# A change to a kernel

A Trainium2 kernel in raw Bass. Each change is traced through the code before it is run; then its result is given, and at the end why.

## The inputs

From the reference program:

~~~python
kernel_name = 'mk_decoder_postln_d1_seqx_r8_54f13d'
~~~

The reference program's inputs, by name, type and shape:

~~~text
x: float32 [32, 56, 128]
ctx_1024: float32 [32, 1500, 128]
L0_attn_W_in: float32 [128, 128]
L0_attn_b_in: float32 [128]
L0_attn_W_qkva: float32 [2048, 128]
L0_attn_b_qkva: float32 [2048]
L0_attn_W_y: float32 [128, 512]
L0_attn_b_y: float32 [128]
L0_attn_W_out: float32 [128, 128]
L0_attn_b_out: float32 [128]
L0_attn_h0_re: float32 [8, 32, 32]
L0_attn_h0_im: float32 [8, 32, 32]
L0_xattn_Wq: float32 [128, 128]
L0_xattn_Wk: float32 [128, 128]
L0_xattn_Wv: float32 [128, 128]
L0_xattn_Wo: float32 [128, 128]
L0_ffn_attn_mask: bool [512, 512]
L0_ffn_Wg: float32 [128, 16]
L0_ffn_Wq: float32 [16, 128, 64]
L0_ffn_bq: float32 [16, 64]
L0_ffn_Wkv: float32 [16, 128, 128]
L0_ffn_bkv: float32 [16, 128]
L0_ffn_Wo: float32 [16, 64, 128]
L0_ffn_bo: float32 [128]
L0_ffn_ln_g: float32 [128]
L0_ffn_ln_b: float32 [128]
~~~

## The kernel

This version passes the check below. Parts that the changes do not touch are left out, as marked.

~~~python
from contextlib import ExitStack
import numpy as np
import concourse.bass as bass
from concourse import mybir
F32 = mybir.dt.float32
F32R = mybir.dt.float32r
ACT = mybir.ActivationFunctionType
ALU = mybir.AluOpType
AX = mybir.AxisListType
BATCH, TIME, DM = 32, 56, 128
HEADS, DH = 8, 32
PAIRS = HEADS // 2
TP = 64
GB = 4
GROUPS = BATCH // GB
PB = PAIRS * GB
GT = GB * TIME
# ... lines 18 to 33 left out
def spread(ap, axis, count):
    ap = ap.unsqueeze(axis)
    shape = list(ap.shape)
    shape[axis] = count
    return ap.broadcast_to(shape)
class Chain:
    def __init__(self, eng, sem, base):
        self.eng, self.sem, self.base, self.n = eng, sem, base, 0
# ... lines 42 to 46 left out
FILLS = [(0, "VB", 0), (0, "VB", 1), (1, "VB", 2), (1, "VB", 3), (1, "Z", 0), (2, "QB", 0), (2, "QB", 1),
         (3, "QB", 2), (3, "QB", 3), (3, "U", 0), (4, "VA", 0), (4, "VA", 1), (5, "VA", 2), (5, "VA", 3),
         (5, "A", 0), (5, "A", 1), (6, "QA", 0), (6, "QA", 1), (6, "O", 0), (6, "O", 1), (7, "QA", 2), (7, "QA", 3)]
RING = {(kind, k): i % 2 for i, (_, kind, k) in enumerate(FILLS)}
# ... lines 51 to 57 stand in the diff
    HALF = PAIRS // 2
    HB = HALF * GB
    LAST = GROUPS - 1
    with ExitStack() as ctx:
        def sb(name, shape):
            return ctx.enter_context(nc.sbuf_tensor("m_" + name, shape, F32))
        def sem(name):
            return ctx.enter_context(nc.semaphore("m_" + name))
# ... lines 66 to 70 left out
        bcol = sb("bcol", [128, 2])
        wv, bv = sb("wv", [128, 512]), sb("bv", [128, 512])
# ... lines 73 to 76 left out
        uT = sb("uT", [128, GB, TP])
        uS = sb("uS", [128, GB, SLOTS, 32])
        ag = sb("ag", [128, 2, 8, TP])
        mag, root = sb("mag", [128, 8 * TP]), sb("root", [128, 8 * TP])
        qk = sb("qk", [128, 4, PAIRS, GB, TP])
# ... lines 82 to 87 left out
        gd = sb("gd", [128, 3, PAIRS, GB, TP])
# ... lines 89 to 95 left out
        v1 = sb("v1", [128, GB * 2, 512])
        sm = sb("sm", [128, 2, 2, GB, 2, TP])
        ysb = sb("ysb", [128, PAIRS, GB, 2, TIME])
        z2 = sb("z2", [128, GT])
# ... lines 100 to 103 left out
        s_x, s_ident, s_front, s_load = sem("x_loaded"), sem("ident_loaded"), sem("front_loaded"), sem("rest_loaded")
# ... lines 105 to 107 left out
        s_pfill, s_pevac = sem("fills_for_act"), sem("fills_read_by_act")
        s_vfill, s_vevac = sem("fills_for_dve"), sem("fills_read_by_dve")
        s_silu, s_us = sem("silu_ready"), sem("slot_u_ready")
        s_sq, s_mag, s_root, s_inv, s_rho = sem("squares"), sem("mag2_ready"), sem("root_ready"), sem("inv_ready"), sem("rho_ready")
        s_pp, s_gates = sem("phases_ready"), sem("gates_ready")
# ... lines 113 to 118 stand in the diff
        s_dve, s_pool = sem("dve_chain"), sem("pool_chain")
        s_bout = sem("bout_added")
        s_pads, s_h0pad, s_signs, s_h0sign = sem("pads_set"), sem("h0_zeroed"), sem("signs_set"), sem("h0_signed")
        s_stats = sem("stats_ready")
        s_ln, s_root1, s_x1 = sem("ln_chain"), sem("rstd_root"), sem("x1_ready")
# ... lines 124 to 129 stand in the diff
            ahead = {"VB": 0, "QB": 1, "VA": 1, "U": 2, "A": 2, "QA": 2}[kind]
# ... lines 131 to 138 stand in the diff
            for _, other, j in FILLS:
                if (other, j) == (kind, k):
                    return fills_before(g, dve) + n
                n += (other in TO_DVE) == dve and has(other, g)
        def ahead_index(kind, g, k):
            dve = kind in TO_DVE
            return sum((other in TO_DVE) == dve for other, _, _ in AHEAD[:AHEAD.index((kind, g, k))])
        def silu_index(g, kind):
# ... lines 147 to 160 stand in the diff
            x_v = io["x"].rearrange("(j two) t d -> (two t) j d", two=2)
            sp.dma_start(x1[:, 0:4, :], x_v[:, 0:4, :]).then_inc(s_x0, 16)
            sp.dma_start(win[:], io["w_inT"]).then_inc(s_front, 16)
            sp.dma_start(bcol[:], io["b_col"]).then_inc(s_front, 16)
            sp.dma_start(wgate[:], io["w_gate"]).then_inc(s_front, 16)
            sp.dma_start(bgate[:], io["b_gate"]).then_inc(s_front, 16)
            sp.dma_start(wqk[:], io["w_qk"]).then_inc(s_load, 16)
            sp.dma_start(bqk[:], io["b_qk"]).then_inc(s_load, 16)
            sp.dma_start(wv[:], io["w_v"]).then_inc(s_load, 16)
            sp.dma_start(bv[:], io["b_v"].partition_broadcast(128)).then_inc(s_load, 16)
            sp.dma_start(mask[:], io["mask"]).then_inc(s_load, 16)
# ... lines 172 to 178 left out
            def spread_gates(j, half):
                for hh in range(2):
                    for odd in range(2):
                        for r in range(2):
                            rows = slice(64 * hh + 32 * r, 64 * hh + 32 * r + 32)
                            sp.dma_start(gd[rows, :, 2 * half + odd, :, :].rearrange("p g b t -> p g (b t)"),
                                         gx[64 * hh + 32 * odd:64 * hh + 32 * odd + 32, :, GB * half:GB * half + GB, :].rearrange(
                                             "p g b t -> p g (b t)")).then_inc(s_exp[half], 16)
            def spread_group(j):
                sp.wait_ge(s_gates, j + 1)
                sp.wait_ge(s_rho, j + 1)
                for half in range(2):
                    sp.wait_ge(s_h0, 2 * j + half - 1) if not (isinstance(j, int) and j == 0) else None
# ... lines 192 to 196 left out
        def _(pe):
            held = {0: None, 1: None}
            def fill(kind, g, k, index, bank):
                if held[bank] is not None:
                    pe.wait_ge(*held[bank])
                out = pb[bank]
                if kind == "U":
                    pe.matmul(out[:, 0:GT], win[:], xT[:, bass.ds(g * GT, GT)], start=True, stop=True).then_inc(s_pfill, 1)
                if kind == "A":
                    for c in range(2):
                        m = pe.matmul(out[:, c * GT:(c + 1) * GT], wgate[:, k, c, :], uT[:, :, 0:TIME], start=(c == 0), stop=(c == 1),
                                      skip_group_check=True)
                    m.then_inc(s_pfill, 1)
                if kind in ("QA", "QB"):
                    for c in range(2):
                        m = pe.matmul(out[:, c * GT:(c + 1) * GT], wqk[:, k, 2 * (kind == "QB") + c, :], uT[:, :, 0:TIME],
                                      start=(c == 0), stop=(c == 1), skip_group_check=True)
                    m.then_inc(s_pfill, 1)
                if kind in ("VA", "VB"):
                    cols = slice(256 * (kind == "VB"), 256 * (kind == "VB") + 256)
# ... lines 217 to 223 stand in the diff
                                      start=(i == 0), stop=(i == 2 * PAIRS - 1))
                    m.then_inc(s_pfill, 1)
                if kind == "O":
                    pe.matmul(out[0:ROWS, 0:DM], z2[:, k * ROWS:(k + 1) * ROWS], wout[:], start=True, stop=True).then_inc(s_vfill, 1)
                held[bank] = (s_vevac, index + 1) if kind in TO_DVE else (s_pevac, 2 * index + 2)
            def scores(step):
                pair, tile = step // 2, step % 2
                for b in range(GB):
                    pbi = pair * GB + b
                    for hh in range(2):
                        rows = slice(64 * hh, 64 * hh + 64)
                        bank = pb[2 + hh][:, :].rearrange("p (b v t) -> p b v t", b=GB, v=2)
                        for q in range(4):
                            slot, prt = 4 * tile + q, slice(32 * q, 32 * q + 32)
                            if slot < 6:
                                h = HALVES[slot]
                                out = bank[prt, b, :, :].rearrange("p v (n two h) -> p v n two h", two=2, h=h)[:, :, :, 1, :]
                                lhs = kl[rows, slot, pbi, :] if h > 1 else kv[rows, pbi, 0:TP:2]
                                rhs = ql[rows, slot, :, pbi, :].rearrange("p v (n h) -> p v n h", h=h)
                            else:
                                d = slice(32 * (slot - 6), 32 * (slot - 6) + 32)
                                out, lhs, rhs = bank[prt, b, :, d], kv[rows, pbi, d], qv[rows, :, pbi, d]
                            m = pe.matmul(out, lhs, rhs, start=True, stop=True, skip_group_check=True)
                m.then_inc(s_S, 1)
            def mix(g, step):
                pair, tile = step // 2, step % 2
                pe.wait_ge(s_mask, 8 * g + step + 2)
                for b in range(GB):
                    for hh in range(2):
                        u = 2 * pair + hh
                        m = pe.matmul(pb[4 + pair][64 * hh:64 * hh + 64, b * 2 * TIME:(b + 1) * 2 * TIME].rearrange("p (v t) -> p v t", v=2),
                                      v1[:, 2 * b + tile, 64 * u:64 * u + 64], sm[:, step % 2, hh, b, :, 0:TIME],
                                      start=False, stop=True, skip_group_check=True)
                m.then_inc(s_Y, 1)
            def initial(g, half):
                pe.wait_ge(s_lev, 2 * g + half + 1)
                pe.wait_ge(s_klev, 2 * g + half + 1)
                if not isfirst(g):
                    pe.wait_ge(s_yev, 4 * g - 2 + 2 * half)
                for pair in range(HALF * half, HALF * half + HALF):
                    m = pe.matmul(pb[4 + pair][:, 0:2 * GT].rearrange("p (b v t) -> p b v t", b=GB, v=2)[:, :, 0, :], h0[:, pair, :],
                                  qf[:, pair, :, 0:TIME], start=True, stop=True, skip_group_check=True)
                m.then_inc(s_h0, 1)
            def body(g):
                initial(g, 0)
# ... lines 269 to 278 stand in the diff
                    if step + 1 < 8:
                        scores(step + 1)
                    for at, kind, k in FILLS:
                        if at != step or not has(kind, g):
                            continue
                        if kind == "Z":
                            pe.wait_ge(s_yev, 4 * g)
                        if (kind, k) == ("VA", 0):
                            pe.wait_ge(s_us, 8 * g + 16)
                        if (kind, k) == ("A", 0):
                            pe.wait_ge(s_silu, silu_index(g, "U") + 1)
                        if (kind, k) == ("O", 0):
                            pe.wait_ge(s_silu, silu_index(g, "Z") + 1)
                        fill(kind, g + 2 if kind == "U" else g, k, fill_index(g, kind, k), RING[kind, k])
            pe.wait_ge(s_ident, 16)
            pe.wait_ge(s_x0, 16)
            for j in range(TILES):
# ... lines 296 to 300 left out
                if j == 3:
                    pe.wait_ge(s_front, 64)
                    pe.wait_ge(s_xt, 1)
                    fill("U", 0, 0, 0, 0)
            pe.wait_ge(s_silu, 1)
            pe.wait_ge(s_xt, 4)
            for i, (kind, g, k) in enumerate(AHEAD):
                if i == 0:
                    continue
                if (kind, g, k) == ("QA", 0, 0):
                    pe.wait_ge(s_signs, 4)
                if (kind, k) == ("VA", 0):
                    pe.wait_ge(s_load, 144)
                    pe.wait_ge(s_us, 8)
                if (kind, g, k) == ("A", 1, 0):
                    pe.wait_ge(s_silu, 2)
                fill(kind, g, k, ahead_index(kind, g, k), i % 2)
            pe.wait_ge(s_h0sign, 2)
            body(0)
            with pe.Fori(1, GROUPS - 2) as g:
                for i, k in ((0, 2), (1, 3)):
                    held[i] = (s_pevac, 2 * fills_before(g, False) - 2 + 2 * i)
                body(g)
            for i in range(2):
                held[i] = (s_pevac, 2 * fills_before(GROUPS - 2, False) - 2 + 2 * i)
            body(GROUPS - 2)
            body(LAST)
            pe.wait_ge(s_yev, 4 * GROUPS)
# ... lines 329 to 335 stand in the diff
                t = pe.transpose(pb[4 + j // 4][:, (j % 4) * ROWS:(j % 4 + 1) * ROWS], x1[:, j, :], ident[0:ROWS, 0:ROWS])
                if j % 4 == 3:
                    t.then_inc(s_x1T_ps, 1)
        @block.scalar
        def _(act):
# ... lines 341 to 343 left out
            act.dma_start(bout[:], io["b_out"].partition_broadcast(128)).then_inc(s_load, 16)
            act.dma_start(wout[:], io["w_outT"]).then_inc(s_load, 16)
            act.dma_start(wy[:], io["w_yT"]).then_inc(s_load, 16)
            act.dma_start(keep["hmask"][:], io["hmask"]).then_inc(s_load, 16)
            def silu(idx, count, bank, bias):
                act.wait_ge(s_pfill, count + 1)
                if not (isinstance(idx, int) and idx == 0):
                    act.wait_ge(s_silu, idx)
                act.activation(silu_a[:], bank[:, 0:GT], ACT.Sigmoid, bias=bias).then_inc(s_pevac, 1)
                act.activation(silu_b[:], bank[:, 0:GT], ACT.Identity, bias=bias).then_inc(s_pevac, 1)
            def read(kind, g, k, index, bank):
# ... lines 355 to 361 stand in the diff
                        pair = HALF * (kind == "QB") + c
                        i = act.activation(qk[:, k, pair, :, 0:TIME], src, ACT.Identity,
                                           bias=bqk[:, 4 * k + pair:4 * k + pair + 1])
                    i.then_inc(s_pevac, 1)
            def slot_tokens(g, idx):
                act.wait_ge(s_silu, idx + 1)
                for slot in range(SLOTS):
# ... lines 369 to 374 left out
                    act.activation(dst, src, ACT.Copy).then_inc(s_us, 1)
            def squares(g, gates_read):
                act.wait_ge(s_pevac, gates_read)
                for r in range(2):
                    act.activation(sq[:, r, :], ag[:, r, :, :].rearrange("p c t -> p (c t)"), ACT.Square).then_inc(s_sq, 1)
            def roots(g):
                act.wait_ge(s_mag, g + 1)
                act.activation(root[:], mag[:], ACT.Sqrt).then_inc(s_root, 1)
            def y_out(g, pair):
# ... lines 384 to 394 stand in the diff
                    for k in range(4):
                        read("QB", g + 1, k, fill_index(g, "QB", k), RING["QB", k])
# ... lines 397 to 402 stand in the diff
                    for k in range(2):
                        read("A", g + 2, k, fill_index(g, "A", k), RING["A", k])
                    act.wait_ge(s_gates, g + 2)
                    act.wait_ge(s_rho, g + 2)
                    squares(g + 2, 2 * fill_index(g, "A", 1) + 2)
# ... lines 408 to 410 left out
                    for k in range(4):
                        read("QA", g + 2, k, fill_index(g, "QA", k), RING["QA", k])
                y_out(g, 3)
            for i, (kind, g, k) in enumerate(AHEAD):
                index = ahead_index(kind, g, k)
                if kind == "U":
                    act.wait_ge(s_front, 64)
                    silu(g, index, pb[i % 2], bcol[:, 0:1])
# ... lines 419 to 425 stand in the diff
                        act.wait_ge(s_pp, 1)
                    if (kind, g, k) == ("QA", 1, 0):
                        act.wait_ge(s_qv, 1)
                        act.wait_ge(s_kv, 1)
                    read(kind, g, k, index, i % 2)
                if (kind, k) == ("A", 1):
                    act.wait_ge(s_gates, g) if g else None
                    act.wait_ge(s_rho, g) if g else None
                    squares(g, 2 * index + 2)
                    roots(g)
            body(0)
            with act.Fori(1, GROUPS - 2) as g:
                body(g)
            body(GROUPS - 2)
            body(LAST)
            silu(15, fills_before(LAST, False) + 1, pb[0], bcol[:, 1:2])
            act.wait_ge(s_ln, TILES + 1)
            act.activation(rstd[:], rstd[:], ACT.Sqrt).then_inc(s_root1, 1)
        @block.gpsimd
        def _(pool):
            pool.memset(uT[:], 0.0).then_inc(s_pads, 1)
# ... lines 447 to 449 left out
            def silu(count, out):
                pool.wait_ge(s_pevac, 2 * count + 2)
                pool.tensor_tensor(out, silu_a[:].rearrange("p (b t) -> p b t", b=GB),
                                   silu_b[:].rearrange("p (b t) -> p b t", b=GB), ALU.mult).then_inc(s_silu, 1)
            def half_of(a, half):
                return a[:, HALF * half:HALF * half + HALF].rearrange("p a b t -> p (a b t)")
            def rho(g, base):
                c = Chain(pool, s_pool, base)
                pool.wait_ge(s_inv, g + 1)
                if not isfirst(g):
# ... lines 460 to 465 left out
            def turn_k(g, half, base):
# ... lines 467 to 469 left out
                pool.wait_ge(s_pevac, qk_read(g, half))
# ... lines 471 to 474 left out
                if not isfirst(g):
                    pool.wait_ge(s_S, 8 * g - 4 + 4 * half)
                pool.tensor_tensor(kv[:, HB * half:HB * half + HB].rearrange("p c t -> p (c t)"), ka, kb, ALU.add).then_inc(s_kv, 1)
                return c.n
            def levels_k(g, half, base):
# ... lines 480 to 483 left out
                for h in HALVES[::-1][1:]:
                    slot = HALVES.index(h)
# ... lines 486 to 493 left out
                    else:
                        c.step(pool.tensor_tensor(ko, ks, sv[:, :, 0, :], ALU.mult))
                        c.wait()
                        total = rk[:].rearrange("p (n two h) -> p n two h", two=2, h=h)[:, :, 1, h - 1]
                        c.step(pool.tensor_tensor(sv[:, :, 0, :], sv[:, :, 0, :], spread(total, 2, h), ALU.mult))
# ... lines 499 to 504 stand in the diff
                w = wqk[:, kind].rearrange("p a (hh r d) -> p a hh r d", hh=2, r=2)[:, :, :, 1, :]
                pool.tensor_scalar(w, w, -1.0, None, ALU.mult).then_inc(s_signs, 1)
# ... lines 507 to 509 left out
            h0im = h0[:].rearrange("p a (hh r e) -> p a hh r e", hh=2, r=2)[:, :, :, 1, :]
            pool.tensor_scalar(h0im, h0im, sign, None, ALU.mult).then_inc(s_h0sign, 1)
            pool.tensor_scalar(wy[:, 1, :, :], wy[:, 1, :, :], sign, None, ALU.mult).then_inc(s_h0sign, 1)
# ... lines 513 to 518 stand in the diff
            n += rho(1, n)
            pool.wait_ge(s_load, 16 * 9)
            pool.wait_ge(s_xt_ps, 4)
            pool.tensor_tensor(x1[:], x1[:], spread(bout[0:ROWS, :], 1, TILES), ALU.add).then_inc(s_bout, 1)
            START, STEPS = n, 2 * (2 + 12) + 1
            def body(g):
# ... lines 525 to 532 stand in the diff
                    pool.wait_ge(s_us, 8 * g + 16)
                    silu(fill_index(g, "U", 0), uT[:, :, 0:TIME])
# ... lines 535 to 540 stand in the diff
            with pool.Fori(1, GROUPS - 2) as g:
# ... lines 542 to 548 stand in the diff
            dve.memset(psum[:, 1024:2048], 0.0).then_inc(s_mask, 1)
            def cmul_split(c, t, out0, out1):
                c.step(dve.tensor_tensor(out0, t[0][0], t[1][1], ALU.subtract))
                c.step(dve.tensor_tensor(out1, t[0][1], t[1][0], ALU.add))
            def squares(g):
                dve.wait_ge(s_sq, 2 * g + 2)
                if not isfirst(g):
                    dve.wait_ge(s_rho, g)
                dve.tensor_tensor(mag[:], sq[:, 0, :], sq[:, 1, :], ALU.add).then_inc(s_mag, 1)
            def gates_1(c, g):
                dve.wait_ge(s_root, g + 1)
                c.step(dve.tensor_scalar(den[:], mag[:], 1.0, None, ALU.add))
                c.wait()
                c.step(dve.tensor_tensor(inv[:], root[:], den[:], ALU.mult))
                c.wait()
                c.step(dve.reciprocal(third[:], inv[:]))
                c.wait()
                dve.tensor_tensor(inv[:], third[:], den[:], ALU.mult).then_inc(s_inv, 1)
                dve.wait_ge(s_inv, g + 1)
                t = tmp[:, 1, 0:8 * TP]
                c.step(dve.tensor_tensor(t, inv[:], inv[:], ALU.mult))
                c.wait()
                c.step(dve.tensor_tensor(t, t, mag[:], ALU.mult))
                c.wait()
                c.step(dve.tensor_scalar(t, t, -0.5, 1.5, ALU.mult, ALU.add))
                c.wait()
                c.step(dve.tensor_tensor(inv[:], inv[:], t, ALU.mult))
                c.wait()
                dve.tensor_tensor(pp[:].rearrange("p r c t -> p r (c t)"), ag[:].rearrange("p r c t -> p r (c t)"),
                                  spread(inv[:], 1, 2), ALU.mult).then_inc(s_pp, 1)
            def eighths(t):
                return t.rearrange("p r c (n j) -> p r (c n) j", j=8)
            def gates_2(c, g):
                run, one = eighths(gx[:, 1:3]), eighths(pp[:])
                dve.wait_ge(s_pp, g + 1)
                if not isfirst(g):
# ... lines 585 to 589 left out
                for j in range(1, 8):
                    c.step(dve.tensor_tensor(ta, run[:, :, :, j - 1], spread(one[:, 0, :, j], 1, 2), ALU.mult))
                    c.step(dve.tensor_tensor(tb, run[:, :, :, j - 1], spread(one[:, 1, :, j], 1, 2), ALU.mult))
# ... lines 593 to 595 left out
            def gates_3(c, g):
# ... lines 597 to 601 left out
                for n in range(1, 8):
                    c.step(dve.tensor_tensor(ta, bp[:, :, :, n - 1], spread(run[:, 0, :, n - 1, 7], 1, 2), ALU.mult))
                    c.step(dve.tensor_tensor(tb, bp[:, :, :, n - 1], spread(run[:, 1, :, n - 1, 7], 1, 2), ALU.mult))
                    c.wait()
                    cmul_split(c, ((ta[:, 0], ta[:, 1]), (tb[:, 0], tb[:, 1])), bp[:, 0, :, n], bp[:, 1, :, n])
                    c.wait()
                run, b = eighths(gx[:, 1:3]), bp[:].rearrange("p r c n -> p r (c n)")
                ta = tmp[:, :, 0:512].rearrange("p r (m j) -> p r m j", j=8)
                tb = tmp[:, :, 512:1024].rearrange("p r (m j) -> p r m j", j=8)
                for r in range(2):
                    c.step(dve.tensor_tensor(ta[:, r], run[:, r], spread(b[:, 0], 2, 8), ALU.mult))
                    c.step(dve.tensor_tensor(tb[:, r], run[:, r], spread(b[:, 1], 2, 8), ALU.mult))
# ... lines 614 to 616 left out
                dve.tensor_tensor(run[:, 1], ta[:, 1], tb[:, 0], ALU.add).then_inc(s_gates, 1)
            def turn_q(c, g, half):
                k = 2 * g + half
                dve.wait_ge(s_exp[half], 128 * g + 128)
                if not (isfirst(g) and half == 0):
                    dve.wait_ge(s_klev, k)
                pre = gd[:, 0, HALF * half:HALF * half + HALF].rearrange("p a b t -> p (a b t)")
                two = suf[:].rearrange("p (n two) -> p n two", two=2)
                dve.tensor_copy(rk[:], pre).then_inc(s_rk, 1)
                dve.tensor_copy(two[:, :, 0], pre.rearrange("p (n two) -> p n two", two=2)[:, :, 1]).then_inc(s_rk, 1)
                dve.memset(two[:, :, 1], 1.0).then_inc(s_rk, 1)
                dve.wait_ge(s_pevac, qk_read(g, half))
                dve.wait_ge(s_gates, g + 1 + (half == 1 and not isfinal(g)))
                q = qk[:, 0:2, HALF * half:HALF * half + HALF].rearrange("p k a b t -> p k (a b t)")
                cr, ci = (gd[:, i, HALF * half:HALF * half + HALF].rearrange("p a b t -> p (a b t)") for i in (1, 2))
                ta, tb = (tmp[:, i].rearrange("p (v x) -> p v x", v=2) for i in range(2))
                out = qv[:, :, HB * half:HB * half + HB].rearrange("p v c t -> p v (c t)")
                c.step(dve.tensor_tensor(ta, q, spread(cr, 1, 2), ALU.mult))
                c.step(dve.tensor_tensor(tb, q, spread(ci, 1, 2), ALU.mult))
                c.wait()
                if not isfirst(g):
                    dve.wait_ge(s_S, 8 * g - 4 + 4 * half)
                dve.tensor_tensor(out[:, 0], ta[:, 0], tb[:, 1], ALU.subtract).then_inc(s_turn, 1)
                dve.tensor_tensor(out[:, 1], ta[:, 1], tb[:, 0], ALU.add).then_inc(s_qv, 1)
            def levels(c, g, half, sizes):
                pre = gd[:, 0, HALF * half:HALF * half + HALF].rearrange("p a b t -> p (a b t)")
                if sizes[0] == 1:
                    dve.wait_ge(s_rk, 3 * (2 * g + half) + 3)
                    dve.wait_ge(s_turn, 2 * g + half + 1)
                    dve.wait_ge(s_qv, 2 * g + half + 1)
                for h in sizes:
                    slot = HALVES.index(h)
                    pv = pre.rearrange("p (n two h) -> p n two h", two=2, h=h)
                    for v in range(2):
                        qs = qv[:, v, HB * half:HB * half + HB].rearrange("p c (n two h) -> p (c n) two h", two=2, h=h)[:, :, 1, :]
                        qo = ql[:, slot, v, HB * half:HB * half + HB].rearrange("p c (n h) -> p (c n) h", h=h)
                        c.step(dve.tensor_tensor(qo, qs, pv[:, :, 1, :], ALU.mult))
                    c.wait()
                    c.step(dve.tensor_tensor(pv[:, :, 1, :], pv[:, :, 1, :], spread(pv[:, :, 0, h - 1], 2, h), ALU.mult))
# ... lines 656 to 666 stand in the diff
                    dve.wait_ge(s_Y, 8 * g + step - 1)
                dve.tensor_tensor(sm[:, step % 2].rearrange("p u b v t -> p (u b v) t"),
# ... lines 669 to 674 stand in the diff
                    dve.wait_ge(s_vfill, index + tl + 1)
                    dve.tensor_tensor(tokens, pb[banks[tl]][0:ROWS, 0:DM], tokens, ALU.add).then_inc(s_vevac, 1)
                    dve.wait_ge(s_vevac, index + tl + 1)
                    dve.bn_stats(stats[:, row, :].rearrange("p a d -> p (a d)"), tokens).then_inc(s_stats, 1)
# ... lines 679 to 681 left out
            c = Chain(dve, s_dve, 0)
            squares(0)
# ... lines 684 to 736 stand in the diff
            STEPS = body(0, START)
            with dve.Fori(1, GROUPS - 2) as g:
                body(g, START + STEPS * g)
# ... lines 740 to 746 stand in the diff
            dve.wait_ge(s_ln, TILES)
            dve.tensor_scalar(rstd[:], mv[:, :, 1], EPS, None, ALU.add).then_inc(s_ln, 1)
# ... lines 749 to 756 left out
def cross(nc, io, keep, late, psum, pb):
# ... lines 758 to 761 left out
    with ExitStack() as ctx:
        def sb(name, shape, dt=F32):
            return ctx.enter_context(nc.sbuf_tensor("x_" + name, shape, dt))
        def sem(name):
            return ctx.enter_context(nc.semaphore("x_" + name))
# ... lines 767 to 795 left out
        def _(sp):
            for dst, src in ((wq, "xq3"), (wk, "xk"), (wvx, "xv"), (wo, "xo")):
                sp.dma_start(dst[:], io[src]).then_inc(s_w, 16)
            def context(m, par):
                sp.dma_start(raw[par][:], io["ctx"][m].rearrange("(p k) d -> p k d", k=KT_N) if isinstance(m, int) else
                             io["ctx"][bass.ds(m, 1)].rearrange("a (p k) d -> p (a k) d", k=KT_N)).then_inc(s_ctx[par], 16)
            def stack(par):
                for part, half in enumerate((khi, khi, klo)):
                    for q in range(QN):
                        sp.dma_start(k3[par][32 * part:32 * part + 32, q, :].bitcast(F32), half[par][32 * q:32 * q + 32, :].bitcast(F32)).then_inc(s_k3[par], 16)
# ... lines 806 to 814 left out
                sp.dma_start(dst, src).then_inc(late["sem"], 16)
# ... lines 816 to 830 left out
            sp.wait_ge(late["sem"], 16 * len(late["loads"]))
        @block.tensor
        def _(pe):
# ... lines 834 to 842 left out
            def transposes(m, par, c, f):
                if c == 0:
                    pe.wait_ge(s_ctx[par], 16 * (m // 2 + 1) if isinstance(m, int) else 8 * (m - par) + 16)
# ... lines 846 to 863 left out
            def piece(n, par, k, f, has_v, has_tk):
                if k < 3 and has_v:
                    vals(1 - par, k, f)
                elif k >= 3 and has_tk:
# ... lines 868 to 899 left out
            def batch(n, par, first, has_v, has_tk):
# ... lines 901 to 903 left out
                for k in range(KT_N):
# ... lines 905 to 913 left out
                    if k == 2 and par == 0 and not first:
                        out_proj((n - 1) // 2 if isinstance(n, int) else pair_of[0] - 1)
                    if k >= 1:
                        if k == 1:
                            pe.wait_ge(s_read, 2 + (sfill(n) - 6 if not (isinstance(n, int) and n == 0) else 9))
# ... lines 919 to 931 left out
        def _(act):
            act.sem_inc(s_act, 2)
            for f in range(16):
                q, c = f // 4, f % 4
                act.wait_ge(s_qf, f + 1)
                act.activation(qr[:, q, c * 4 * ROWS:(c + 1) * 4 * ROWS], pb[f % 4][0:96, 0:4 * ROWS], ACT.Copy).then_inc(s_qhi, 1)
            def k_hi(par, c, f, bank):
                act.wait_ge(s_stage, f + 1)
                act.activation(khi[par][:, c * CH:(c + 1) * CH], bank[:, 0:CH], ACT.Copy).then_inc(s_khi, 1)
# ... lines 941 to 963 left out
        def _(dve):
# ... lines 965 to 974 left out
            def blocks(n, par):
                src = qr[:, :, bass.ds(n * TIME, TIME)].bitcast(F32)
                dve.tensor_tensor(qbd[par][:], spread(src, 2, HQ),
                                  keep["hmask"][0:96, 0:HQ].unsqueeze(1).unsqueeze(3).broadcast_to([96, QN, HQ, TIME]), ALU.mult).then_inc(s_qbd, 1)
            def t_read(par, c, f, bank):
                dve.wait_ge(s_stage, f + 1)
                dve.tensor_copy(ctxT[par][:, c * CH:(c + 1) * CH], bank[:, 0:CH]).then_inc(s_read, 1)
            def k_lo(par, c, f, bank, khis):
                dve.wait_ge(s_khi, khis)
                dve.tensor_tensor(klo[par][:, c * CH:(c + 1) * CH], bank[:, 0:CH],
                                  khi[par][:, c * CH:(c + 1) * CH].bitcast(F32), ALU.subtract).then_inc(s_read, 1)
            def v_read(par, c, f, bank):
                dve.wait_ge(s_stage, f + 1)
                dve.tensor_copy(vx[par][:, 4 * c:4 * c + 4, :], bank[0:KP, :].rearrange("p (t d) -> p t d", t=4)).then_inc(s_read, 1)
            def tk(m, par, f, p):
                for k, what in enumerate(("T0", "T1", "K0", "T2", "K1", "K2")):
                    c, bank = int(what[1]), bank_stage[(p + k) % 2]
                    if what[0] == "T":
                        t_read(par, c, f + k, bank)
                    else:
                        k_lo(par, c, f + k, bank, 3 * m + c + 1)
# ... lines 996 to 1014 left out
            def residual(i):
                row = bass.ds(i, 1)
                dve.wait_ge(s_out, i + 1)
                dve.tensor_tensor(x1[:, row, :].rearrange("p a d -> p (a d)"), pb[7][0:ROWS, 0:DM],
                                  x1[:, row, :].rearrange("p a d -> p (a d)"), ALU.add).then_inc(s_res, 1)
                dve.wait_ge(s_res, i + 1)
                dve.bn_stats(stats[:, row, :].rearrange("p a d -> p (a d)"), x1[:, row, :].rearrange("p a d -> p (a d)")).then_inc(s_stats, 1)
            def pair(i, last):
                batch(2 * i, 0, True, not last, i)
                if not (isinstance(i, int) and i == 0):
                    residual(i - 1)
# ... lines 1026 to 1030 left out
            residual(TILES - 1)
# ... lines 1032 to 1035 left out
            dve.tensor_scalar(rstd[:], mv[:, :, 1], EPS, None, ALU.add).then_inc(s_ln, 1)
# ... lines 1037 to 1041 left out
def experts(nc, io, keep, late, psum, pb):
# ... lines 1043 to 1045 left out
    with ExitStack() as ctx:
        def sb(name, shape, dt=F32):
            return ctx.enter_context(nc.sbuf_tensor("e_" + name, shape, dt))
        def sem(name):
            return ctx.enter_context(nc.semaphore("e_" + name))
# ... lines 1051 to 1082 left out
        s_y_ps, s_var, s_root, s_res, s_outn, s_fin = (sem(n) for n in ("scattered", "variance", "root", "residual", "out_normed", "out_stored"))
# ... lines 1084 to 1181 left out
        def _(dve):
# ... lines 1183 to 1191 left out
            dve.tensor_tensor(lg[:], L, spread(red[:], 2, EX), ALU.subtract).then_inc(s_sub, 1)
            dve.wait_ge(s_exp, 1)
            c.step(dve.tensor_reduce(red[:], lg[:], AX.X, ALU.add))
# ... lines 1195 to 1198 left out
            for h in range(CAP):
                dve.tensor_tensor(pr[:, 0:KL, h, :], lg[:], spread(red[:], 2, EX), ALU.mult).then_inc(s_pr, 1)
            iota = spread(w["iota"][:], 1, 16)
# ... lines 1202 to 1204 left out
            for rnd, idx in enumerate((i1, i2)):
                c.step(dve.tensor_reduce(m1[:], sc[:], AX.X, ALU.max))
                c.wait()
                c.step(dve.tensor_tensor(t1[:], sc[:], spread(m1[:], 2, BATCH), ALU.is_equal))
# ... lines 1209 to 1213 left out
                if rnd == 0:
                    c.step(dve.tensor_tensor(t1[:], iota, spread(idx[:], 2, BATCH), ALU.is_equal))
                    c.wait()
                    c.step(dve.scalar_tensor_tensor(sc[:], t1[:], -4.0, sc[:], ALU.mult, ALU.add))
# ... lines 1218 to 1227 left out
            dve.tensor_tensor(oh[:], iota, spread(i1[:], 2, BATCH), ALU.is_equal).then_inc(s_oh, 1)
# ... lines 1229 to 1234 left out
            for e in range(EX):
                dve.wait_ge(s_qkv_ps, e + 1)
                dve.tensor_tensor(qkv[:, e, :, :], pb[4 + e % 4][0:TIME, 0:CAP * 192].rearrange("l (c x) -> l c x", c=CAP),
                                  spread(w["bqkv"][:, e, :], 1, CAP), ALU.add).then_inc(s_qkv, 1)
            dve.wait_ge(s_qkv, EX)
            for i in range(CAP):
                for j in range(CAP):
                    c.step(dve.tensor_tensor(ta[:], qkv[:, :, i, 0:EDH], qkv[:, :, j, EDH:2 * EDH], ALU.mult))
                    c.wait()
                    dve.tensor_reduce(att[:, :, i, j], ta[:], AX.X, ALU.add).then_inc(s_att, 1)
# ... lines 1245 to 1256 left out
            for i in range(CAP):
# ... lines 1258 to 1260 left out
                dve.tensor_tensor(av[:, i, :, :], ta[:], tb[:], ALU.add).then_inc(s_av, 1)
# ... lines 1262 to 1265 left out
            for f in range(8):
# ... lines 1267 to 1269 left out
                dve.tensor_tensor(ao[:, c0:c0 + 7:2, :], pb[4 + f % 4][0:TIME, :].rearrange("l (s d) -> l s d", s=4),
                                  spread(w["bo"][0:TIME, :], 1, 4), ALU.add).then_inc(s_ao, 1)
# ... lines 1272 to 1275 left out
            for r in range(2):
# ... lines 1277 to 1283 left out
                dve.tensor_scalar(rstd[:], mv[:, :, 1], EPS, None, ALU.add).then_inc(s_var, 1)
# ... lines 1285 to 1304 left out
        psum = ctx.enter_context(nc.psum_tensor("psum", [128, 8 * 512], F32))
        pb = [psum[:, 512 * i:512 * i + 512] for i in range(8)]
# ... lines 1307 to 1377 left out
~~~

## The check

Each version is built for the chip and then run in the instruction-level simulator with its race detector on. The run must end, and the outputs must be finite and agree with the reference within bounds. A version can fail by a data race, a semaphore race, a deadlock, NaN or inf, wrong values, a read of memory that it has not written, or a refusal by the build. The simulator fills memory that was never written with NaN and refuses most reads of bytes that still belong to an earlier tile.

## Change 1, to the kernel above

~~~diff
--- before.py
+++ after.py
@@ -51,7 +51,7 @@
 AHEAD = [("U", 0, 0), ("A", 0, 0), ("A", 0, 1), ("QA", 0, 0), ("QA", 0, 1), ("QA", 0, 2), ("QA", 0, 3),
          ("QB", 0, 0), ("QB", 0, 1), ("QB", 0, 2), ("QB", 0, 3), ("VA", 0, 0), ("VA", 0, 1), ("VA", 0, 2), ("VA", 0, 3),
          ("U", 1, 0), ("A", 1, 0), ("A", 1, 1), ("QA", 1, 0), ("QA", 1, 1), ("QA", 1, 2), ("QA", 1, 3)]
-TO_DVE = ("VA", "VB", "O")
+TO_DVE = ("O",)
 def mixer(nc, io, keep, psum, pb):
     x1, xT = keep["x1"], keep["xT"]
     ident = keep["ident"]
@@ -113,6 +113,7 @@
         s_exp = [sem("gates_spread0"), sem("gates_spread1")]
         s_rk = sem("rho_for_pool")
         s_turn = sem("q_turned_first")
+        s_v = sem("v_ready")
         s_qv, s_kv, s_lev, s_klev = sem("q_turned"), sem("k_turned"), sem("q_levels"), sem("k_levels")
         s_S, s_mask, s_Y, s_yev = sem("scores_filled"), sem("scores_masked"), sem("y_step_done"), sem("y_read")
         s_h0 = sem("h0_added")
@@ -124,6 +125,8 @@
         s_x1T_ps, s_x1T = sem("x1T_in_psum"), sem("x1T_ready")
         def isfirst(g):
             return isinstance(g, int) and g == 0
+        def isfinal(g):
+            return isinstance(g, int) and g == LAST
         def has(kind, g):
             if kind in ("Z", "O"):
                 return not isfirst(g)
@@ -131,8 +134,8 @@
             return not (isinstance(g, int) and g + ahead > LAST)
         def fills_before(g, dve):
             if dve:
-                return 4 if isfirst(g) else 2 + 10 * g
-            return 18 if isfirst(g) else 17 + 12 * g if not (isinstance(g, int) and g == LAST) else 17 + 12 * (g - 1) + 5
+                return 0 if isfirst(g) else 2 * g - 2
+            return len(AHEAD) if isfirst(g) else 21 + 20 * g if not isfinal(g) else 21 + 20 * (g - 1) + 13
         def fill_index(g, kind, k):
             dve = kind in TO_DVE
             n = 0
@@ -147,14 +150,12 @@
             if isinstance(g, int) and g == LAST:
                 return 14
             return 1 + 2 * g if kind == "Z" else 2 + 2 * g
-        def isfinal(g):
-            return isinstance(g, int) and g == LAST
         def qk_read(g, half):
             if isinstance(g, int) and (g == 0 or (g == 1 and half == 0)):
                 return 2 * ahead_index("QB" if half else "QA", g, 3) + 2
             if half == 0:
                 return 2 * (fills_before(g - 1, False) if not isinstance(g, int) else fill_index(g - 2, "QA", 3) + 1)
-            return 2 * (fill_index(g - 1, "QB", 3) + 1 if isinstance(g, int) else fills_before(g, False) - 7)
+            return 2 * (fill_index(g - 1, "QB", 3) + 1 if isinstance(g, int) else fills_before(g, False) - 11)
         block = ctx.enter_context(nc.Block())
         @block.sync
         def _(sp):
@@ -217,7 +218,7 @@
                     for tile in range(2):
                         m = pe.matmul(out[:, 256 * tile:256 * tile + 256], uS[:, k, 4 * tile:4 * tile + 4, :], wv[:, cols],
                                       start=(tile == 0), stop=(tile == 1), skip_group_check=True)
-                    m.then_inc(s_vfill, 1)
+                    m.then_inc(s_pfill, 1)
                 if kind == "Z":
                     for i in range(2 * PAIRS):
                         m = pe.matmul(out[:, 0:GT], wy[:, i % 2, i // 2, :], ysb[:, i // 2, :, i % 2, :],
@@ -269,10 +270,9 @@
                 scores(0)
                 for step in range(8):
                     if step == 0:
-                        pe.wait_ge(s_vevac, ahead_index("VA", 0, 3) + 1 if isfirst(g) else
-                                   fills_before(g, True))
+                        pe.wait_ge(s_v, 8 * g + 4)
                     if step == 4:
-                        pe.wait_ge(s_vevac, fill_index(g, "VB", 3) + 1)
+                        pe.wait_ge(s_v, 8 * g + 8)
                     mix(g, step)
                     if step == 3:
                         initial(g, 1)
@@ -329,7 +329,7 @@
             fill("Z", LAST, 0, fills_before(LAST, False) + 1, 0)
             pe.wait_ge(s_silu, 16)
             for k in range(2):
-                fill("O", LAST, k, fills_before(LAST, True) + 6 + k, k)
+                fill("O", LAST, k, fills_before(LAST, True) + 2 + k, k)
             for j in range(TILES):
                 if j % 4 == 0:
                     pe.wait_ge(s_x1, j + 4)
@@ -355,7 +355,10 @@
                 act.wait_ge(s_pfill, index + 1)
                 for c in range(2):
                     src = pb[bank][:, c * GT:(c + 1) * GT].rearrange("p (b t) -> p b t", b=GB)
-                    if kind == "A":
+                    if kind in ("VA", "VB"):
+                        half = kind == "VB"
+                        i = act.activation(v1[:, 2 * k + c, 256 * half:256 * half + 256], pb[bank][:, 256 * c:256 * c + 256], ACT.Copy)
+                    elif kind == "A":
                         i = act.activation(ag[:, k, c * GB:(c + 1) * GB, 0:TIME], src, ACT.Identity,
                                            bias=bgate[:, 2 * k + c:2 * k + c + 1])
                     else:
@@ -384,11 +387,15 @@
                 act.wait_ge(s_Y, 8 * g + 2 * pair + 2)
                 act.activation(ysb[:, pair, :, :, :].rearrange("p b v t -> p (b v t)"), pb[4 + pair][:, 0:2 * GT], ACT.Copy).then_inc(s_yev, 1)
             def body(g):
+                if not isfirst(g):
+                    act.wait_ge(s_Y, 8 * g)
+                for k in range(4):
+                    read("VB", g, k, fill_index(g, "VB", k), RING["VB", k])
                 if has("Z", g):
                     silu(silu_index(g, "Z"), fill_index(g, "Z", 0), pb[RING["Z", 0]], bcol[:, 1:2])
                 y_out(g, 0)
                 if has("QB", g):
-                    act.wait_ge(s_vfill, fill_index(g, "VB", 3) + 1)
+                    act.wait_ge(s_pfill, fill_index(g, "VB", 3) + 1)
                     slot_tokens(g + 1, 1 if isfirst(g) else silu_index(g - 1, "U") if isinstance(g, int) else 2 * g)
                     act.wait_ge(s_qv, 2 * g + 2)
                     act.wait_ge(s_kv, 2 * g + 2)
@@ -397,6 +404,9 @@
                 if has("U", g):
                     silu(silu_index(g, "U"), fill_index(g, "U", 0), pb[RING["U", 0]], bcol[:, 0:1])
                 y_out(g, 1)
+                if has("VA", g):
+                    for k in range(4):
+                        read("VA", g + 1, k, fill_index(g, "VA", k), RING["VA", k])
                 y_out(g, 2)
                 if has("A", g):
                     act.wait_ge(s_pp, g + 2)
@@ -419,7 +429,7 @@
                     if g == 0:
                         act.wait_ge(s_pads, 3)
                         slot_tokens(0, 0)
-                if kind == "A" or kind in ("QA", "QB"):
+                else:
                     if (kind, g, k) == ("QA", 0, 0):
                         act.wait_ge(s_signs, 4)
                     if (kind, g, k) == ("A", 1, 0):
@@ -499,6 +509,20 @@
                         c.wait()
                 return c.n
             pool.wait_ge(s_pads, 3)
+            def values(g, half):
+                kind = "VB" if half else "VA"
+                for k in range(4):
+                    if isfirst(g) and not half:
+                        count = ahead_index("VA", 0, k) + 1
+                    elif half:
+                        count = fill_index(g, kind, k) + 1
+                    elif isinstance(g, int):
+                        count = fill_index(g - 1, kind, k) + 1
+                    else:
+                        count = fills_before(g, False) - 6 - (3 - k)
+                    pool.wait_ge(s_pevac, 2 * count)
+                    part = v1[:, 2 * k:2 * k + 2, 256 * half:256 * half + 256]
+                    pool.tensor_tensor(part, part, spread(bv[:, 256 * half:256 * half + 256], 1, 2), ALU.add).then_inc(s_v, 1)
             silu(0, uT[:, :, 0:TIME])
             pool.wait_ge(s_load, 16 * 9)
             for kind in (0, 3):
@@ -513,6 +537,7 @@
             n = rho(0, 0)
             n += turn_k(0, 0, n)
             n += levels_k(0, 0, n)
+            values(0, 0)
             pool.wait_ge(s_pfill, ahead_index("QB", 0, 3) + 1)
             pool.wait_ge(s_us, 8)
             silu(ahead_index("U", 1, 0), uT[:, :, 0:TIME])
@@ -525,8 +550,9 @@
                 n = START + STEPS * g - isfinal(g)
                 n += turn_k(g, 1, n)
                 n += levels_k(g, 1, n)
+                values(g, 1)
                 if has("Z", g):
-                    pool.wait_ge(s_vfill, fill_index(g, "VB", 0)) if not isfirst(g) else None
+                    pool.wait_ge(s_vfill, fills_before(g, True)) if not (isinstance(g, int) and g == 1) else None
                     silu(fill_index(g, "Z", 0), z2[:].rearrange("p (b t) -> p b t", b=GB))
                 if has("U", g):
                     pool.wait_ge(s_pfill, fill_index(g, "QB", 3) + 1)
@@ -535,6 +561,7 @@
                 if not isfinal(g):
                     n += turn_k(g + 1, 0, n)
                     n += levels_k(g + 1, 0, n)
+                    values(g + 1, 0)
                 if has("U", g):
                     n += rho(g + 2, n)
             body(0)
@@ -542,7 +569,7 @@
                 body(g)
             body(GROUPS - 2)
             body(LAST)
-            pool.wait_ge(s_vfill, fills_before(LAST, True) + 6)
+            pool.wait_ge(s_vfill, fills_before(LAST, True) + 2)
             silu(fills_before(LAST, False) + 1, z2[:].rearrange("p (b t) -> p b t", b=GB))
         @block.vector
         def _(dve):
@@ -656,11 +683,6 @@
                     c.wait()
                 if sizes[-1] == 32:
                     dve.tensor_tensor(pre, qv[:, 0, HB * half:HB * half + HB].rearrange("p c t -> p (c t)"), pre, ALU.mult).then_inc(s_lev, 1)
-            def values(kind, index, k, bank):
-                half = kind == "VB"
-                dve.wait_ge(s_vfill, index + 1)
-                dve.tensor_tensor(v1[:, 2 * k:2 * k + 2, 256 * half:256 * half + 256], pb[bank][:, :].rearrange("p (a c) -> p a c", a=2),
-                                  spread(bv[:, 256 * half:256 * half + 256], 1, 2), ALU.add).then_inc(s_vevac, 1)
             def masked(g, step):
                 dve.wait_ge(s_S, 8 * g + step + 1)
                 if not (isfirst(g) and step < 2):
@@ -669,6 +691,7 @@
                                   psum[:, 1024:2048].rearrange("p (n t) -> p n t", t=TP),
                                   spread(mask[:, step % 2, :], 1, 4 * GB), ALU.mult).then_inc(s_mask, 1)
             def residual(j0, index, banks):
+                dve.wait_ge(s_bout, 1)
                 for tl in range(2):
                     row = bass.ds(j0 + tl, 1)
                     tokens = x1[:, row, :].rearrange("p a d -> p (a d)")
@@ -684,53 +707,40 @@
             gates_1(c, 0)
             gates_2(c, 0)
             gates_3(c, 0)
-            dve.wait_ge(s_load, 16 * 9)
-            for k in range(4):
-                values("VA", ahead_index("VA", 0, k), k, AHEAD.index(("VA", 0, k)) % 2)
             turn_q(c, 0, 0)
             levels(c, 0, 0, [1, 2, 4, 8, 16, 32])
             squares(1)
             gates_1(c, 1)
             gates_2(c, 1)
-            dve.wait_ge(s_bout, 1)
             START = c.n
             def body(g, base):
                 c = Chain(dve, s_dve, base)
                 masked(g, 0)
                 if has("QB", g):
                     gates_3(c, g + 1)
-                if not isfirst(g):
-                    dve.wait_ge(s_Y, 8 * g)
-                for k in range(2):
-                    values("VB", fill_index(g, "VB", k), k, RING["VB", k])
                 masked(g, 1)
                 turn_q(c, g, 1)
-                for k in range(2, 4):
-                    values("VB", fill_index(g, "VB", k), k, RING["VB", k])
-                levels(c, g, 1, [1, 2, 4])
+                levels(c, g, 1, [1])
                 masked(g, 2)
-                levels(c, g, 1, [8, 16, 32])
+                levels(c, g, 1, [2, 4, 8, 16, 32])
                 masked(g, 3)
                 masked(g, 4)
                 if has("QB", g):
                     turn_q(c, g + 1, 0)
-                    for k in range(4):
-                        if k == 2:
-                            masked(g, 5)
-                        values("VA", fill_index(g, "VA", k), k, RING["VA", k])
-                    levels(c, g + 1, 0, [1, 2, 4])
-                else:
-                    masked(g, 5)
-                masked(g, 6)
+                    levels(c, g + 1, 0, [1])
+                masked(g, 5)
+                if has("QB", g):
+                    levels(c, g + 1, 0, [2, 4])
+                if has("A", g):
+                    squares(g + 2)
                 if has("QB", g):
                     levels(c, g + 1, 0, [8, 16, 32])
-                if has("A", g):
-                    squares(g + 2)
-                if has("O", g):
-                    residual(2 * g - 2, fill_index(g, "O", 0), [RING["O", k] for k in range(2)])
+                masked(g, 6)
                 if has("A", g):
                     gates_1(c, g + 2)
                 masked(g, 7)
+                if has("O", g):
+                    residual(2 * g - 2, fill_index(g, "O", 0), [RING["O", k] for k in range(2)])
                 if has("A", g):
                     gates_2(c, g + 2)
                 return c.n
@@ -740,7 +750,7 @@
             n = START + STEPS * (GROUPS - 2)
             n += body(GROUPS - 2, n)
             body(LAST, n)
-            residual(2 * LAST, fills_before(LAST, True) + 6, (0, 1))
+            residual(2 * LAST, fills_before(LAST, True) + 2, (0, 1))
             dve.wait_ge(s_stats, TILES)
             for j in range(TILES):
                 dve.bn_aggr(mv[:, j, :], stats[:, j, :]).then_inc(s_ln, 1)
~~~

### Trace

1. Hunks in order.
- `TO_DVE` shrinks to `("O",)`, so VA and VB fills count as ACT fills.
- New semaphore `s_v`; `isfinal` moves up.
- `fills_before` gets new constants, and the `qk_read` offset goes from -7 to -11.
- PE: V fills increment `s_pfill`; steps 0 and 4 wait on `s_v`; the final O index offset goes from 6 to 2.
- ACT: `read` copies V from `pb[bank]` to `v1`. VB reads open the body and VA reads follow `y_out(g, 1)`. The AHEAD branch becomes `else`.
- Pool: new `values` adds `bv` in place in `v1`; the `s_vfill` waits are renumbered.
- DVE: `values` is removed, levels, squares and residual are regrouped, and the `s_bout` wait moves into `residual`.

2. `fills_before` constants. AHEAD holds 22 entries, none of them O. Body 0 has no Z or O, so it adds 22-3=19 fills, which gives 41, and 21+20*1=41. A middle body adds 20. Body 6 has VB 4, Z 1, QB 4 and VA 4, which is 13, so `fills_before(7, False)` = 21+120+13 = 154. For O, body 1 starts at 0 and each body adds 2; 2g-2 agrees. All the start counts are right.

3. `qk_read` in the loop. In body g-1, QB3 is the ninth of 20 fills, so its count is fb(g)-20+9 = fb(g)-11. For g=1, body 0 gives 22+4+4=30, and 41-11=30. For half 0, QA3 of body g-2 is the last fill, so fb(g-1) is right.

4. Pool `values` counts. In a middle body VA3 is fill 4+1+4+1+4=14, so its count is fb(g)-6, and k subtracts 3-k. This matches `fills_before(g, False) - 6 - (3 - k)`. `read` issues two `i.then_inc(s_pevac, 1)` per fill, so `2 * count` covers both copies. `bv` is loaded before `values(0, 0)` because Pool has passed `pool.wait_ge(s_load, 16 * 9)`. The operands `part` and `bv` are SBUF, so Pool touches no PSUM, which it could not reach.

5. Can ACT overwrite `v1` while `mix` still reads it? VB writes columns 256 to 511, which steps 4 to 7 of the previous body read; `act.wait_ge(s_Y, 8 * g)` covers that. VA writes columns 0 to 255, read in steps 0 to 3; `y_out(g, 1)` waits for `s_Y` 8g+4 first. The new values reach PE through `s_v`: 4 from `values(0,0)`, 8 after VB of body 0, then 8g+4 and 8g+8. The counts match the PE waits.

6. Does the new ACT order lock up? PE step 1 fills VB2 and VB3 once VB0 and VB1 are read, and ACT reads them before anything else in the body. QB reads need `s_qv` 2g+2, which comes from `turn_q(c, g, 1)` after only `masked(g, 1)`. VA reads wait for step 3's mix; PE needs them freed only at step 5. A reads follow `y_out(g, 2)`, which needs step 5's mix and hence `masked(g, 5)`; DVE's `squares(g + 2)` comes after that mask. Pool's VB additions depend on QB data of the previous body and on VB copies, both before step 4. No cycle appears in the printed lines.

7. O and its residual. At step 6 PE issues `scores(7)` before O0 and O1. Step 7's QA2 and QA3 wait for `s_vevac`, which DVE's `residual` gives after `masked(g, 7)`. That mask needs scores 7, already issued, and `s_Y` up to step 5. This closes. Pool's rewrite of `z2` waits for `fills_before(g, True)` = 2g-2 O fills, all of body g-1's and earlier.

8. Loop entry `held`. QA2 is FILLS position 20 (bank 0) and QA3 position 21 (bank 1). Their read counts are 2fb-2 and 2fb, as `2 * fills_before(g, False) - 2 + 2 * i` yields. This closes.

9. The tail. Is `fills_before(LAST, False) + 1` still the index of the last Z? In body 7 the non-O fills are VB0 154, VB1 155, VB2 156, VB3 157 and Z 158. The tail Z is therefore index 159, or +5. Formerly VB belonged to DVE, so Z was +0 and the tail Z +1. The diff renumbers the tail O but leaves the three Z lines at +1, index 155.

10. Consequence on ACT. `silu(15, fills_before(LAST, False) + 1, pb[0], bcol[:, 1:2])` runs `act.wait_ge(s_pfill, count + 1)` with 156. The body's own fills bring `s_pfill` to 159, and ACT consumed fill 159 in this body, so the wait is already met. The tail Z would need 160.
Does something else order it? `act.wait_ge(s_silu, 15)` is met by the body's Z product (index 14). ACT's previous instruction is `y_out(7, 3)`, whose `s_yev` increment is what releases PE's `pe.wait_ge(s_yev, 4 * GROUPS)` before `fill("Z", LAST, 0, ..., 0)`. So the order runs from ACT to PE, never from PE's tail matmuls to ACT's sigmoid.

11. The accesses. PE writes `pb[0]` with 2*PAIRS = 8 matmuls over GT = 224 columns, all 128 partitions. ACT reads `bank[:, 0:GT]` of that same bank twice. Nothing orders them. The Trainium skill (PSUM page) says a TensorE write beside a ScalarE read in one bank and quadrant is a collision. `pb[0]` then holds old O0 data in the same columns, so a too-early read would also be wrong.

12. Pool has the same stale count. `silu(fills_before(LAST, False) + 1, ...)` waits for `s_pevac` 2*155+2 = 312, while body 7 alone brings it to 318. The final sigmoid and identity need 320. Pool may therefore read `silu_a` and `silu_b` while ACT writes them: a second unordered pair. Its `s_vfill` wait for 14 concerns O fills, not these copies.

13. PE's final O waits `s_silu` 16, which Pool supplies early, so the tail keeps moving instead of hanging. DVE's tail residual index 12+2=14 matches the O count.

14. Weighing. Every body count closes, and the stale tail Z index is the deciding fault. The ACT and PE accesses to `pb[0]`, and the Pool and ACT accesses to `silu_a` and `silu_b`, lack any order on every schedule. Wrong values could follow, but the race detector should speak first. The forecast is a data race.

Verdict before the run: it fails with a data race (chance of passing: 3 in 100).

### Result

The version failed with a data race.

~~~text
PsumBankConflict: PSUM bank conflict (core 0): Activation READ(psum) and the earlier DVE READ(psum) both use PSUM bank 0, partitions 0-31, and nothing orders them: the earlier instruction is DVE instruction #1110 and engine Activation is only synchronized with DVE instructions through #1109.
Prior Instruction I-4158 : DVE TensorTensor wait:S[m_fills_for_dve]>=13 out=[dt.float32@x1_set+1536:[[2048, 112], [1, 128]]] in=[dt.float32@psum_set:[[4096, 112], [1, 128]], dt.float32@x1_set+1536:[[2048, 112], [1, 128]]] op=AluOpType.add  update:S[m_fills_read_by_dve]++1
Current Instruction I-2425 : ACT Activation wait:S[m_silu_ready]>=15 out=[dt.float32@m_silu_a_set:[[224, 128], [1, 224]]] in=[dt.float32@psum_set:[[4096, 128], [1, 224]], dt.float32@m_bcol_set+1:[[2, 128], [1, 1]], 1, 0] func=ActivationFunctionType.Sigmoid  update:S[m_fills_read_by_act]++1
~~~

## Trying a fix

Steps 9 to 11 found this stale tail index. The message shows another earlier user of bank 0: DVE's O0 residual, waiting for `m_fills_for_dve` 13. A wait for 156 fills is already met, so ACT's sigmoid, after `m_silu_ready` 15, bypasses PE's wait for that read. Three lines need +5.

~~~diff
--- before.py
+++ after.py
@@ -327,5 +327,5 @@
             body(LAST)
             pe.wait_ge(s_yev, 4 * GROUPS)
-            fill("Z", LAST, 0, fills_before(LAST, False) + 1, 0)
+            fill("Z", LAST, 0, fills_before(LAST, False) + 5, 0)
             pe.wait_ge(s_silu, 16)
             for k in range(2):
@@ -449,5 +449,5 @@
             body(GROUPS - 2)
             body(LAST)
-            silu(15, fills_before(LAST, False) + 1, pb[0], bcol[:, 1:2])
+            silu(15, fills_before(LAST, False) + 5, pb[0], bcol[:, 1:2])
             act.wait_ge(s_ln, TILES + 1)
             act.activation(rstd[:], rstd[:], ACT.Sqrt).then_inc(s_root1, 1)
@@ -571,5 +571,5 @@
             body(LAST)
             pool.wait_ge(s_vfill, fills_before(LAST, True) + 2)
-            silu(fills_before(LAST, False) + 1, z2[:].rearrange("p (b t) -> p b t", b=GB))
+            silu(fills_before(LAST, False) + 5, z2[:].rearrange("p (b t) -> p b t", b=GB))
         @block.vector
         def _(dve):
~~~

ACT now waits for fill 160, which PE issues after `s_vevac` 13, so DVE's read precedes ACT's. Pool and the tail O0 wait for 320 reads, which is exactly 160 fills read twice. No wait exceeds its final count. The body counts and the regrouped DVE order close in the printed lines. The remaining risk is a fault in left-out lines that this early stop hid, so passing is likely. Chance of passing: 88 in 100.

The patched version passed the check.

The pass confirms that the three lines at `+ 5` together suffice; none was tested alone, and the patched version was not run on a chip. The patch cures the fault: ACT and Pool now wait for counts that only the tail Z and its two reads bring. It adds no wait and gives up no part of the change. The printed code shows no further place that needs the same correction.

## Why change 1 failed

A wait for at least a count orders only the increments needed to reach that count. Once the body's own fills have passed it, it says nothing of a later fill. The rule follows from the code's `wait_ge` and `then_inc` on `s_pfill`.

Before the change VB was counted for DVE, so body 7's Z was the first fill in ACT's count, at `+ 0`, and the tail Z stood at `+ 1`. That wait could be met only by the tail fill, which PE issues after DVE's read of O0.

A run on the chip would go wrong if the reads overlap: the Trainium skill's PSUM page says a ScalarE read beside a VectorE read in one bank and quadrant raises the collision error and mostly returns wrong data. Without overlap, a Sigmoid that runs before the tail Z takes stale contents.

The trace in hindsight. The forecast was right, and steps 9 and 10 decided it. Step 11 paired ACT with PE's tail Z; the checker reported the DVE read of O0, left open by the same missing wait.

Step 11, "old O0 data in the same columns", is false: O0 writes columns 0 to 127 and 112 partitions; columns 128 to 223 hold body 7's Z.

Step 6, "after only `masked(g, 1)`", is false: `masked(g, 0)` and `gates_3` precede `turn_q`, which also waits on `s_exp`, `s_klev`, `s_pevac` and `s_gates`. That step leaned on partly left-out code.

Step 12's second fault (312 against 320) is real by the code but was not run separately; the patched version removes it. The pass of the patched version supports, but does not by itself prove, the closed counts.

To carry over. When fills move from one engine's semaphore count to another's, recompute every hand-written offset into either count, in the bodies and after them, since a stale smaller count can be met before the fill it stands for and then does not order that fill.
